# A change to a kernel

A Trainium2 kernel in raw Bass. Each change is traced through the code before it is run; then its result is given, and at the end why.

## The inputs

The reference program's inputs, by name, type and shape:

~~~text
L0_attn_hidden_states: float32 [8, 512, 128]
L0_attn_norm_w: float32 [128]
L0_attn_in_proj_w: float32 [128, 5152]
L0_attn_conv_w: float32 [3072, 4]
L0_attn_conv_b: float32 [3072]
L0_attn_dt_bias: float32 [32]
L0_attn_A_log: float32 [32]
L0_attn_D: float32 [32]
L0_attn_gate_norm_w: float32 [2048]
L0_attn_out_proj_w: float32 [2048, 128]
L0_ffn_ln1_g: float32 [128]
L0_ffn_ln1_b: float32 [128]
L0_ffn_w1: float32 [512, 128]
L0_ffn_b1: float32 [512]
L0_ffn_ln2_g: float32 [512]
L0_ffn_ln2_b: float32 [512]
L0_ffn_w2: float32 [128, 512]
L0_ffn_b2: float32 [128]
~~~

## The kernel

This version passes the check below. Parts that the changes do not touch are left out, as marked.

~~~python
from contextlib import ExitStack
import concourse.bass as bass
from concourse import mybir
F32 = mybir.dt.float32
F32R = mybir.dt.float32r
BF16 = mybir.dt.bfloat16
ALU = mybir.AluOpType
ACT = mybir.ActivationFunctionType
AX_X = mybir.AxisListType.X
P = 128
NB, S, DM = 8, 512, 128
H, HP, G, NS, KW = 32, 64, 8, 64, 4
DI = H * HP
CH = S // P
NCH = NB * CH
UNITS, R = G // 2, 4
SLOTS = UNITS * R
TILES = 10
CONVS = 6
HID = 512
HT = HID // P
EPS = 1e-5
MAGIC = 1.5 * 2.0 ** 23
Z0, X0, B0, C0, DT0 = 0, DI, 2 * DI, 2 * DI + G * NS, 2 * DI + 2 * G * NS
DPROJ = DT0 + H
PLAN = [[2], [3, 4], [0, 1], [5]]
CONV_ORDER = [(q, t) for q in range(UNITS) for r in range(R) for t in PLAN[r]]
NCONV = len(CONV_ORDER)
def tap_numbers():
    found, n = {}, 0
    for q in range(UNITS):
        for r in range(R):
            for shift in range(1, KW):
                for t in PLAN[r]:
                    found[q, t, shift] = n
                    n += 1
    return found
TAP = tap_numbers()
NTAP = len(TAP)
LAG_SSD, LAG_M, LAG_STATE, LAG_Y, LAG_SUM, LAG_VAR, LAG_FACTOR, LAG_NORM, LAG_OUT = 4, 5, 6, 7, 8, 12, 13, 14, 15
QUANT_SLOT = 7
XN_SLOT = 7
XO_SLOT = LAG_OUT
def back(b, n, lag):
    m = n - lag
    while m < 0:
        b, m = b - 1, m + SLOTS
    if isinstance(b, int) and not 0 <= b < NB:
        return None
    return b, m
def following(b):
    return None if isinstance(b, int) and b + 1 >= NB else b + 1
def misc_plan():
    plan = []
    for q in range(UNITS):
        for r in range(R):
            n = 4 * q + r
            plan.append((n, "xt", LAG_SSD, 0))
            plan.append((n, "s", LAG_STATE, 0))
            if r == 0:
                plan.append((n, "var", LAG_VAR, 0))
# ... lines 62 to 70 left out
MISC = misc_plan()
PROJ = [(4 * q + r, t) for q in range(UNITS) for r in range(R) for t in PLAN[r] + ["z"]]
assert len(PROJ) % 2 == 0
def proj_position(n, t):
    return PROJ.index((n, t))
assert len(MISC) % 2 == 0
def build(nc, hid_in, norm_w, in_w, conv_w, conv_b, dt_bias, a_log, d_skip, gnorm_w, out_w,
          ln1_g, ln1_b, w1, b1, ln2_g, ln2_b, w2, b2, out):
    ctx = ExitStack()
    with ctx:
        def sb(name, shape, dt=F32):
            return ctx.enter_context(nc.sbuf_tensor(name, shape, dt))
        def pb(name, shape, dt=F32):
            return ctx.enter_context(nc.psum_tensor(name, shape, dt))
        def sem(name):
            return ctx.enter_context(nc.semaphore(name))
# ... lines 87 to 117 left out
        xn_dram = nc.dram_tensor("xn_scratch", (P, NCH, DM), F32, kind="Internal").ap()
        res_dram = nc.dram_tensor("residual_scratch", (P, NCH, DM), F32, kind="Internal").ap()
        x1_dram = nc.dram_tensor("x1_scratch", (P, NCH, DM), F32, kind="Internal").ap()
# ... lines 121 to 126 left out
        chan = sb("chan", [P, 2 * CONVS - 1, S])
# ... lines 128 to 133 left out
        xw = sb("xw", [P, 2, CH - 1, P])
        hpk = sb("hpk", [P, 2, CH - 1, NS])
        hbd = sb("hbd", [P, 2, CH - 1, P])
        gated = sb("gated", [P, 2, R, S])
        sq = sb("sq", [P, S])
# ... lines 139 to 141 left out
        rtok = sb("rtok", [P, 2 * CH])
        rexp = sb("rexp", [P, 2 * CH, HP])
        ocm = rexp[:, :, :].rearrange("p c d -> p (c d)")
        def xn_of(ring, b):
            return ring[:, bass.ds(b % 2, 1), :].rearrange("p a s -> p (a s)")
        def chan_of(q, t):
            return 0 if t == 0 else 1 + (CONVS - 1) * (q % 2) + t - 1
        bank = [pb(f"bank{i}", [P, S]) for i in range(8)]
        proj_bank, bc_bank, misc_bank, y_bank, out_bank = bank[0:2], bank[2:4], bank[4:6], bank[6], bank[7]
# ... lines 151 to 206 left out
        tap = sem("tap")
        silu_done = sem("silu_done")
        gate_done = sem("gate_done")
        cb_ready = sem("cb_ready")
# ... lines 211 to 218 left out
        cdec_done = sem("cdec_done")
        pend_done = sem("pend_done")
        m_done = sem("m_done")
        s_ready = sem("s_ready")
        hstep = sem("hstep")
        hbd_done = sem("hbd_done")
        y_ready = sem("y_ready")
        skipped = sem("skipped")
        gated_done = sem("gated_done")
# ... lines 228 to 272 left out
        def after(eng, s, per, b, i):
            if isinstance(b, int) and b * per + i + 1 <= 0:
                return
            eng.wait_ge(s, b * per + (i + 1))
        def raw_t(i):
            return work[:, 1024 * i:1024 * i + 1024].rearrange("p (c d) -> p c d", d=DM)
# ... lines 279 to 298 left out
        def ffn_steps(step, loop):
            for i in range(-1, 2):
                step(i, i % 2, i // 2)
            with loop(1, NB // 2 - 1) as k:
                step(k * 2, 0, k)
                step(k * 2 + 1, 1, k)
            for i in range(NB - 2, NB + 2):
                step(i, i % 2, i // 2)
        def there(i, shift):
            return not isinstance(i, int) or 0 <= i + shift < NB
        def reach(eng, s, value, per, more=0):
            if isinstance(value, int) and value * per + more <= 0:
                return
            eng.wait_ge(s, value * per + more)
        def tile_sources(q):
            found = []
            bsrc = raw_w2[:, P * q:P * q + P]
            csrc = raw_w2[:, G * NS + P * q:G * NS + P * q + P]
            found.append((0, (bsrc, lambda w: w[:, q, 0, :])))
            found.append((1, (csrc, lambda w: w[:, q, 1, :])))
            for t0, at in ((2, X0), (CONVS, Z0)):
                src = raw_w[:, at + 512 * q:at + 512 * q + 512].rearrange("p (a r d) -> p r a d", a=2, r=R)
                found.append((t0, (src, lambda w, t0=t0: w[:, q, t0:t0 + R, :].rearrange("p r (a d) -> p r a d", a=2))))
            return found
        NSMALL = 3 + 2 * UNITS * 4 + 4 + 4
        def misc_position(kind, n, k=0):
            return [j for j, x in enumerate(MISC) if x[0] == n and x[1] == kind][k]
        def misc_of(kind, n, k=0):
            return misc_bank[misc_position(kind, n, k) % 2][:, :]
        block = ctx.enter_context(nc.Block())
        @block.sync
        def _(sp):
# ... lines 331 to 335 left out
            with nc.allow_non_contiguous_dma(reason="small parameters"):
# ... lines 337 to 339 left out
                for a in range(2):
                    half = slice(HP * a, HP * a + HP)
                    for q in range(UNITS):
                        sp.dma_start(cw[half, q, 2:CONVS, :],
                                     conv_w[0:DI].rearrange("(q a r p) k -> q a p r k", q=UNITS, a=2, r=R)[q, a]).then_inc(small_loaded, 16)
                        sp.dma_start(cb_bias[half, q, 2:CONVS],
                                     conv_b[0:DI].rearrange("(q a r p) -> q a p r", q=UNITS, a=2, r=R)[q, a]).then_inc(small_loaded, 16)
                        sp.dma_start(gnw[half, R * q:R * q + R],
                                     gnorm_w.rearrange("(q a r p) -> q a p r", q=UNITS, a=2, r=R)[q, a]).then_inc(small_loaded, 16)
                        sp.dma_start(dskip[half, R * q:R * q + R],
                                     d_skip.rearrange("(q a r) -> q a r", q=UNITS, a=2)[q, a:a + 1].broadcast_to([HP, R])).then_inc(small_loaded, 16)
                for t, at in ((0, DI), (1, DI + G * NS)):
                    sp.dma_start(cw[:, :, t, :], conv_w[at:at + G * NS].rearrange("(q p) k -> p q k", p=P)).then_inc(small_loaded, 16)
# ... lines 353 to 357 left out
            for a in range(2):
                src = out_w.rearrange("(q a r p) d -> a p q r d", q=UNITS, a=2, r=R)[a]
                for q in range(UNITS):
                    sp.dma_start(w_out[HP * a:HP * a + HP, R * q:R * q + R, :], src[:, q]).then_inc(wo_loaded, 16)
            for i in range(4):
                sp.wait_ge(resid, i + 1)
# ... lines 364 to 368 left out
            def batch(b):
                if following(b) is not None:
                    sp.wait_ge(xnt_ready, b + 1)
                    sp.dma_start(xn_stage[:, :, :], xn_dram[:, bass.ds((b + 1) * CH, CH), :]).then_inc(staged, 16)
                if not (isinstance(b, int) and b == 0):
                    sp.wait_ge(x1_done, b)
                    sp.dma_start(x1_dram[:, bass.ds((b - 1) * CH, CH), :], r_stage[:, :, :]).then_inc(x1_stored, 16)
                    sp.wait_ge(x1_stored, b * 16)
                if not (isinstance(b, int) and b == NB):
                    sp.dma_start(r_stage[:, :, :], res_dram[:, bass.ds(b * CH, CH), :]).then_inc(res_loaded, 16)
# ... lines 379 to 381 left out
            batch(NB - 1)
            sp.wait_ge(silu_done, NB * NCONV)
            sp.dma_start(qw[:, 0, :].rearrange("p (t d) -> p t d", d=DM), w1.rearrange("(t p) d -> p t d", p=P)).then_inc(q_load, 16)
            sp.dma_start(qw[:, 1, :], w2).then_inc(q_load, 16)
            batch(NB)
            out_v = out.rearrange("b (c p) d -> b p c d", p=P)
            def store(j):
                sp.wait_ge(f_out, j + 1)
                sp.dma_start(out_v[bass.ds(j, 1)].rearrange("b p c d -> p (b c) d"), fres[:, bass.ds(j * CH, CH), :]).then_inc(f_stored, 16)
            def step(i, par, k):
                if there(i, 1):
                    reach(sp, f_xn, i, CH)
                    sp.dma_start(fx[:, 1 - par, :, :], x1_dram[:, bass.ds((i + 1) * CH, CH), :]).then_inc(f_loaded[1 - par], 16)
                if isinstance(i, int) and i == -1:
                    sp.dma_start(bias1[:, :], b1.rearrange("(o h) -> o h", o=1).broadcast_to([P, HID])).then_inc(b_load, 16)
                if isinstance(i, int) and i == 0:
                    sp.dma_start(bias2[:, :], b2.rearrange("(o h) -> o h", o=1).broadcast_to([P, DM])).then_inc(b_load, 16)
                    sp.dma_start(fres, x1_dram).then_inc(b_load, 16)
                if there(i, -2):
                    store(i - 2)
# ... lines 402 to 404 left out
        def _(gp):
# ... lines 406 to 413 left out
            gp.memset(blockones[:, :], 0.0).then_inc(consts, 1)
            gp.memset(hbd[:, :, :, :], 0.0).then_inc(consts, 1)
            gp.wait_ge(consts, 10)
            gp.affine_select(out=ident_b[:, :], in_=ident_b[:, :], compare_op=ALU.not_equal, fill=1.0, base=0,
# ... lines 418 to 428 left out
            for a in range(2):
                gp.wait_ge(consts, 12 + 3 * UNITS + a)
                gp.memset(blockones[HP * a:HP * a + HP, a:a + 1], 1.0).then_inc(consts, 1)
            gp.wait_ge(consts, 26)
            def rsqrt_chain(s, n0, vsum, r1, r2, rr, width):
# ... lines 434 to 459 left out
            def slot(b, n):
                q, r = divmod(n, R)
                if back(b, n, LAG_NORM) is not None:
                    bb, m = back(b, n, LAG_NORM)
                    v = m // R
                    after(gp, rbc_copied, UNITS, bb, v)
                    after(gp, sq_done, SLOTS, bb, m)
                    gp.tensor_tensor(gated[:, v % 2, m % R, :], gated[:, v % 2, m % R, :], rbs[:, :], ALU.mult).then_inc(normed, 1)
                ssd = back(b, n, LAG_M)
                if ssd is not None:
                    bb, m = ssd
                    mq, mr = divmod(m, R)
                    after(gp, xdt_done, SLOTS, bb, m)
                    after(gp, scanned, 2 * SLOTS, bb, 2 * m + 1)
                    after(gp, s_ready, SLOTS, bb, m - 2)
                    for a in range(2):
                        ldec = (lm[:, mr, a, :].rearrange("p (c i) -> p c i", c=CH)[:, 0:CH - 1, P - 1:P]
                                .broadcast_to([P, CH - 1, HP]))
                        gp.tensor_tensor(xw[:, mr % 2, :, HP * a:HP * a + HP],
                                         xdt[:, mr, :].rearrange("p (c d) -> p c d", c=CH)[:, 0:CH - 1, HP * a:HP * a + HP],
                                         ldec, ALU.mult).then_inc(xw_done, 1)
                    after(gp, cb_copied, 2 * UNITS, bb, 2 * mq + 1)
                    after(gp, xw_done, 2 * SLOTS, bb, 2 * m + 1)
                    gp.tensor_tensor(lm[:, mr, :, :], lm[:, mr, :, :], cbs[:, :, :], ALU.mult).then_inc(m_done, 1)
                yy = back(b, n, LAG_SUM)
                if yy is not None and yy[1] % R > 0:
                    bb, m = yy
                    after(gp, sq_done, SLOTS, bb, m)
                    after(gp, ssum_step, 3 * UNITS, bb, 3 * (m // R) + m % R - 2)
                    gp.tensor_tensor(ssum[:, m // R % 2, :], ssum[:, m // R % 2, :], sq[:, :], ALU.add).then_inc(ssum_step, 1)
                if r == 0 and back(b, n, LAG_VAR) is not None:
                    bb, m = back(b, n, LAG_VAR)
                    v = m // R
                    after(gp, var_copied, UNITS, bb, v)
                    after(gp, rexp_done, UNITS, bb, v - 1)
                    gp.tensor_tensor(rtok[:, :], vtok[:, :], neghalf[:, 0:2 * CH], ALU.pow).then_inc(rstd_done, 1)
            for n in range(SLOTS):
                slot(0, n)
            with gp.Fori(1, NB - 1) as b:
                for n in range(SLOTS):
                    slot(b, n)
            for b in (NB - 1, NB):
                for n in range(SLOTS):
                    slot(b, n)
            gp.wait_ge(xo_ready, NB)
            def step(i, par, k):
                if there(i, 1):
                    reach(gp, f_xaggr, i, CH, 2 * CH)
                    gp.tensor_tensor(ve_x, mv_x[:, :, 1], eps_c[:, 0:CH], ALU.add).then_inc(f_xeps, 1)
                    reach(gp, f_xeps, i, 1, 2)
                    reach(gp, f_xn, i, CH, CH)
                    gp.tensor_tensor(r_x, ve_x, neghalf[:, 0:CH], ALU.pow).then_inc(f_xr, 1)
                if there(i, -1):
                    reach(gp, f_haggr, i, CH)
                    gp.tensor_tensor(ve_h, mv_h[:, :, 1], eps_c[:, 0:CH], ALU.add).then_inc(f_heps, 1)
                    reach(gp, f_heps, i, 1)
                    reach(gp, f_nrm, i, CH, -CH)
                    gp.tensor_tensor(r_h, ve_h, neghalf[:, 0:CH], ALU.pow).then_inc(f_hr, 1)
                if isinstance(i, int) and i == 0:
                    gp.wait_ge(b_load, 48)
                    gp.tensor_tensor(fres, fres, bias2[:, :].unsqueeze(1).broadcast_to([P, NCH, DM]), ALU.add).then_inc(f_xb, 1)
            ffn_steps(step, gp.Fori)
        @block.scalar
        def _(act):
            for i in range(4):
                act.wait_ge(cent, i + 1)
                act.activation(raw_t(i), xc[i], ACT.Square).then_inc(sqd, 1)
            act.wait_ge(w_norm, 1)
            act.activation(wdt_hi[:, :], raw_w2[:, DT0 - 4096:DT0 - 4096 + H], ACT.Copy).then_inc(w_split_dt, 1)
            act.wait_ge(w_norm, 2)
            for q in range(UNITS):
                for t0, src in tile_sources(q):
                    act.activation(src[1](w_hi), src[0], ACT.Copy).then_inc(whi, 1)
            for b in range(NB):
                act.wait_ge(xn_t, b + 1)
                if b >= 2:
                    act.wait_ge(dt_mm, b - 1)
                act.activation(xn_hi[:, b % 2, :], bank[b % 2][:, :], ACT.Copy).then_inc(xnhi, 1)
            act.wait_ge(dtstep_v, 2)
            act.activation(aexp[:, :, :], aexp[:, :, :], ACT.Exp).then_inc(dtstep_a, 1)
            act.wait_ge(dtstep_v, 4)
            act.activation(wk[1], wk[1], ACT.Exp, scale=-1.0).then_inc(dtstep_a, 1)
            act.wait_ge(dtstep_v, 20)
            act.activation(wk[4], wk[4], ACT.Exp, scale=-1.0).then_inc(dtstep_a, 1)
            for i in range(NB):
                act.wait_ge(da_t, i + 1)
                act.activation(da_parts[:, S * i:S * i + S], bank[i % 2][0:96, 0:S // 2].bitcast(BF16), ACT.Copy).then_inc(da_copied, 1)
            act.wait_ge(wo_loaded, 16 * 2 * UNITS)
            act.wait_ge(small_loaded, NSMALL * 16)
            for k in range(SLOTS):
                act.activation(w_out[:, k, :], w_out[:, k, :], ACT.Copy, scale=gnw[:, k:k + 1]).then_inc(wo_scaled, 1)
            act.wait_ge(pr_split, 5)
            act.wait_ge(res_stored, 64)
            act.wait_ge(xnt_ready, 1)
            act.activation(xn_hi[:, 0, :], bank[6][:, :], ACT.Copy).then_inc(hi_done, 1)
            def slot(b, n):
                q, r = divmod(n, R)
                real = not (isinstance(b, int) and b == NB)
                if real:
                    for t in PLAN[r]:
                        ci = CONV_ORDER.index((q, t))
                        after(act, proj_ready, NCONV, b, ci)
                        after(act, silu_done, NCONV, b, ci - 4)
                        act.activation(conv[:, ci % 4, :], proj_bank[proj_position(n, t) % 2][:, :], ACT.Identity,
                                       scale=cw[:, q, t, KW - 1:KW], bias=cb_bias[:, q, t:t + 1]).then_inc(acc_init, 1)
                prev = back(b, n, 1)
                if prev is not None:
                    bb, m = prev
                    pq, prr = divmod(m, R)
                    for t in PLAN[prr]:
                        i = CONV_ORDER.index((pq, t))
                        after(act, tap, NTAP, bb, TAP[pq, t, KW - 1])
                        if t == 0:
                            after(act, bt_ready, UNITS, bb, pq - 1)
                            after(act, cb_ready, 2 * UNITS, bb, 2 * (pq - 1) + 1)
                        elif t == 1:
                            after(act, cdec_done, SLOTS, bb, 4 * (pq - 2) + 3)
                        else:
                            after(act, skipped, SLOTS, bb, 4 * (pq - 2) + t - 2)
                        act.activation(chan[:, chan_of(pq, t), :], conv[:, i % 4, :], ACT.Silu).then_inc(silu_done, 1)
                st = back(b, n, LAG_STATE + 1)
                if st is not None:
                    bb, m = st
                    after(act, hstep, 3 * SLOTS, bb, 3 * m + 2)
                    after(act, y_ready, SLOTS, bb, m - 2)
                    for a in range(2):
                        half = slice(HP * a, HP * a + HP)
                        act.activation(hbd[half, m % 2, :, half], hpk[half, m % 2, :, :], ACT.Copy).then_inc(hbd_done, 1)
                yy = back(b, n, LAG_SUM)
                if yy is not None:
                    bb, m = yy
                    after(act, gated_done, SLOTS, bb, m)
                    v = m // R
                    if m % R == 0:
                        after(act, var_ready, UNITS, bb, v - 2)
                        after(act, ssum_step, 3 * UNITS, bb, 3 * v - 1)
                        dst = ssum[:, v % 2, :]
                    else:
                        after(act, ssum_step, 3 * UNITS, bb, 3 * v + m % R - 2)
                        dst = sq[:, :]
                    act.activation(dst, gated[:, v % 2, m % R, :], ACT.Square).then_inc(sq_done, 1)
                if r == 1 and back(b, n, LAG_FACTOR) is not None:
                    bb, m = back(b, n, LAG_FACTOR)
                    v = m // R
                    after(act, rstd_done, UNITS, bb, v)
                    after(act, rbc_ready, UNITS, bb, v - 1)
                    act.activation(rexp[:, :, :], rtok[:, :].unsqueeze(2).broadcast_to([P, 2 * CH, HP]), ACT.Copy).then_inc(rexp_done, 1)
                ssd = back(b, n, LAG_SSD)
                if n == XN_SLOT and following(b) is not None:
                    after(act, xnt_ready, 1, b, 1)
                    act.activation(xn_of(xn_hi, following(b)), misc_of("xn", n), ACT.Copy).then_inc(hi_done, 1)
                if n == XO_SLOT - 1 and back(b, n, SLOTS) is not None:
                    bb, _ = back(b, n, SLOTS)
                    after(act, out_step, SLOTS, bb, SLOTS - 1)
                    after(act, xo_ready, 1, bb, -1)
                    act.activation(ocm[:, :], out_bank[:, :], ACT.Copy).then_inc(out_copied, 1)
                if r == 0 and back(b, n, LAG_VAR) is not None:
                    bb, m = back(b, n, LAG_VAR)
                    v = m // R
                    after(act, var_ready, UNITS, bb, v)
                    after(act, rstd_done, UNITS, bb, v - 1)
                    act.activation(vtok[:, :], misc_of("var", n)[:, 0:2 * CH], ACT.Identity, scale=1.0 / (DI // G),
                                   bias=eps_c[:, 0:1]).then_inc(var_copied, 1)
                if r == 1 and back(b, n, LAG_M) is not None:
                    bb, m = back(b, n, LAG_M)
                    v = m // R
                    after(act, bt_ready, UNITS, bb, v)
                    after(act, s_ready, SLOTS, bb, m - 1)
                    act.activation(bt[:, :, :], misc_of("bt", n).rearrange("p (c d) -> p c d", c=CH), ACT.Copy).then_inc(bt_copied, 1)
                if ssd is not None:
                    bb, m = ssd
                    after(act, z_ready, SLOTS, bb, m)
                    after(act, gated_done, SLOTS, bb, m - 4)
                    act.activation(gate[:, m % R, :], proj_bank[proj_position(n, "z") % 2][:, :], ACT.Silu).then_inc(gate_done, 1)
                if r == 0 and ssd is not None:
                    bb, m = ssd
                    v = m // R
                    for a in range(2):
                        after(act, cb_ready, 2 * UNITS, bb, 2 * v + a)
                        after(act, m_done, SLOTS, bb, m - 1)
                        act.activation(cbs[:, a, :], misc_of("cb", n, a), ACT.Copy).then_inc(cb_copied, 1)
                if r == 1 and back(b, n, LAG_FACTOR) is not None:
                    bb, m = back(b, n, LAG_FACTOR)
                    v = m // R
                    after(act, rbc_ready, UNITS, bb, v)
                    after(act, normed, SLOTS, bb, 4 * v - 1)
                    act.activation(rbs[:, :], misc_of("rbc", n), ACT.Copy).then_inc(rbc_copied, 1)
            for n in range(SLOTS):
                slot(0, n)
            with act.Fori(1, NB - 1) as b:
                for n in range(SLOTS):
                    slot(b, n)
            for b in (NB - 1, NB):
                for n in range(SLOTS):
                    slot(b, n)
                    if (b, n) == (NB, QUANT_SLOT):
                        act.wait_ge(q_load, 32)
                        for k in range(2):
                            act.activation(qt[:, k, :], qw[:, k, :], ACT.Abs, accum_out=qs[:, k:k + 1]).then_inc(q_abs, 1)
            for k in range(2):
                act.wait_ge(q_t, k + 1)
                act.activation((w1t, w2t)[k][:, :], bank[k][:, :], ACT.Copy).then_inc(q_copied, 1)
            def step(i, par, k):
                if there(i, 0):
                    for c in range(CH):
                        reach(act, f_h, i, CH, c + 1)
                        reach(act, f_nt, i, HT, -HT)
                        act.activation(fge[:, par, c, :], fh[:, c, :], ACT.Gelu).then_inc(f_gelu, 1)
                if there(i, 1):
                    reach(act, f_t, i, 1, 2)
                    reach(act, f_mm1, i, CH, CH)
                    act.activation(fxt, bank[0][:, :], ACT.Identity, scale=fg1[:, :], bias=fb1[:, :]).then_inc(f_tcopy, 1)
                if there(i, -1):
# ... lines 673 to 680 left out
        def _(dve):
            V = nc.vector
# ... lines 683 to 721 left out
            def chain(ins):
                nonlocal step
                step += 1
                ins.then_inc(dtstep_v, 1)
                dve.wait_ge(dtstep_v, step)
# ... lines 727 to 754 left out
            dve.wait_ge(dtstep_a, 1)
            w4 = wk[4].rearrange("p (c h) -> p c h", h=H)
            V.tensor_tensor(w4, dt_all[:, :, :], aexp[:, 0:1, :].broadcast_to([P, NCH, H]), ALU.mult).then_inc(dt_aux, 1)
            dve.wait_ge(dt_aux, 2)
            V.tensor_scalar(wk[4], wk[4], 200.0, None, ALU.min).then_inc(dt_aux, 1)
            dve.wait_ge(dt_aux, 3)
            chain(V.tensor_tensor(w4, w4, aexp[:, 1:2, :].broadcast_to([P, NCH, H]), ALU.mult))
            dve.wait_ge(dtstep_a, 3)
            parts = da_split.rearrange("p (c k h) -> p c k h", k=3, h=H)
            w3, w5 = wk[3].rearrange("p (c h) -> p c h", h=H), wk[5].rearrange("p (c h) -> p c h", h=H)
            chain(V.tensor_copy(parts[:, :, 0, :], w4))
            chain(V.tensor_tensor(w5, w4, parts[:, :, 0, :], ALU.subtract))
            chain(V.tensor_copy(parts[:, :, 1, :], w5))
            chain(V.tensor_tensor(w3, w5, parts[:, :, 1, :], ALU.subtract))
            V.tensor_copy(parts[:, :, 2, :], w3).then_inc(da_split_done, 1)
            for i in range(NB):
                dve.wait_ge(pr_t, i + 1)
                for c in range(CH):
                    at = S * i + P * c
                    V.tensor_tensor_scan(prod[:, at:at + P], bank[2 + i % 2][0:H, P * c:P * c + P], zeros[:, :], 1.0,
                                         ALU.mult, ALU.add).then_inc(pr_scan, 1)
            dve.wait_ge(pr_scan, NCH)
            res = work[0:H, 0:4096]
            V.tensor_copy(pr_parts[0:H, :], prod).then_inc(pr_split, 1)
            dve.wait_ge(pr_split, 1)
            V.tensor_tensor(res, prod, pr_parts[0:H, :], ALU.subtract).then_inc(pr_split, 1)
            dve.wait_ge(pr_split, 2)
            V.tensor_copy(pr_parts[H:2 * H, :], res).then_inc(pr_split, 1)
            dve.wait_ge(pr_split, 3)
            V.tensor_copy(prod, pr_parts[H:2 * H, :]).then_inc(pr_split, 1)
            dve.wait_ge(pr_split, 4)
            V.tensor_tensor(pr_parts[2 * H:3 * H, :], res, prod, ALU.subtract).then_inc(pr_split, 1)
            dve.wait_ge(da_copied, NB)
            V.memset(da_parts[:, :].rearrange("p (c i) -> p c i", i=P)[:, :, 0:1], 0.0).then_inc(da_copied, 1)
            dve.wait_ge(hi_done, 1)
            V.tensor_tensor(xn_lo[:, 0, :], bank[6][:, :], xn_hi[:, 0, :].bitcast(F32), ALU.subtract).then_inc(lo_done, 1)
            def slot(b, n):
                q, r = divmod(n, R)
                real = not (isinstance(b, int) and b == NB)
                ssd, state, yy = back(b, n, LAG_SSD), back(b, n, LAG_STATE), back(b, n, LAG_Y)
                def scans():
                    bb, m = ssd
                    after(dve, y_ready, SLOTS, bb, m - 4)
                    for a in range(2):
                        after(dve, bc_ready, 3 * SLOTS, bb, 3 * m + a)
                        V.tensor_tensor_scan(lm[:, m % R, a, :], bc_bank[(3 * m + a) % 2][:, :], ident4[:, :], 0.0,
                                             ALU.mult, ALU.add).then_inc(scanned, 1)
                def x_times_dt():
                    bb, m = ssd
                    mq, mr = divmod(m, R)
                    after(dve, xt_ready, SLOTS, bb, m)
                    dt_b = (dt_all[:, bass.ds(bb * CH, CH), 8 * mq + mr:8 * mq + mr + 5:4]
                            .unsqueeze(3).broadcast_to([P, CH, 2, HP]))
                    V.tensor_tensor(xdt[:, mr, :].rearrange("p (c a d) -> p c a d", c=CH, a=2),
                                    misc_of("xt", n).rearrange("p (c a d) -> p c a d", c=CH, a=2),
                                    dt_b, ALU.mult).then_inc(xdt_done, 1)
                def taps(shift):
                    for t in PLAN[r]:
                        ci, i = CONV_ORDER.index((q, t)), proj_position(n, t)
                        if shift == 1:
                            after(dve, acc_init, NCONV, b, ci)
                        else:
                            after(dve, tap, NTAP, b, TAP[q, t, shift - 1])
                        V.scalar_tensor_tensor(out=conv[:, ci % 4, shift:S], in0=proj_bank[i % 2][:, 0:S - shift],
                                               scalar=cw[:, q, t, KW - 1 - shift:KW - shift],
                                               in1=conv[:, ci % 4, shift:S], op0=ALU.mult, op1=ALU.add).then_inc(tap, 1)
                def state_step(c):
                    bb, m = state
                    sbank = misc_of("s", n)
                    if c == 0:
                        after(dve, s_ready, SLOTS, bb, m)
                        after(dve, hbd_done, 2 * SLOTS, bb, 2 * (m - 2) + 1)
                        V.tensor_copy(hpk[:, m % 2, 0, :], sbank[:, 0:NS]).then_inc(hstep, 1)
                    else:
                        after(dve, hstep, 3 * SLOTS, bb, 3 * m + c - 1)
                        V.scalar_tensor_tensor(out=hpk[:, m % 2, c, :], in0=hpk[:, m % 2, c - 1, :],
                                               scalar=pend[:, m % R, c:c + 1], in1=sbank[:, NS * c:NS * c + NS],
                                               op0=ALU.mult, op1=ALU.add).then_inc(hstep, 1)
                def chunk_products():
                    bb, m = ssd
                    after(dve, bc_ready, 3 * SLOTS, bb, 3 * m + 2)
                    V.tensor_copy(pend[:, m % R, :].unsqueeze(2),
                                  bc_bank[(3 * m + 2) % 2][:, :].rearrange("p (c i) -> p c i", c=CH)[:, :, P - 1:P]).then_inc(pend_done, 1)
                def decay_c():
                    bb, m = ssd
                    V.tensor_tensor(cdec[:, m % R, :], bc_bank[(3 * m + 2) % 2][:, :], chan[:, chan_of(m // R, 1), :],
                                    ALU.mult).then_inc(cdec_done, 1)
                def skip():
                    bb, m = yy
                    v, mr = divmod(m, R)
                    after(dve, y_ready, SLOTS, bb, m)
                    after(dve, out_step, SLOTS, bb, m - 8)
                    V.scalar_tensor_tensor(out=gated[:, v % 2, mr, :], in0=chan[:, chan_of(v, 2 + mr), :],
                                           scalar=dskip[:, m:m + 1], in1=y_bank[:, :],
                                           op0=ALU.mult, op1=ALU.add).then_inc(skipped, 1)
                def times_gate():
                    bb, m = yy
                    v, mr = divmod(m, R)
                    after(dve, gate_done, SLOTS, bb, m)
                    after(dve, skipped, SLOTS, bb, m)
                    V.tensor_tensor(gated[:, v % 2, mr, :], gated[:, v % 2, mr, :], gate[:, mr, :],
                                    ALU.mult).then_inc(gated_done, 1)
                one_tile = len(PLAN[r]) == 1
                if ssd is not None:
                    scans()
                    if not one_tile:
                        x_times_dt()
                if real:
                    taps(1)
                if ssd is not None and one_tile:
                    x_times_dt()
                if real:
                    taps(2)
                if state is not None and one_tile:
                    state_step(0)
                if real:
                    taps(3)
                if state is not None and not one_tile:
                    state_step(0)
                if ssd is not None:
                    chunk_products()
                if state is not None:
                    state_step(1)
                if ssd is not None:
                    decay_c()
                if yy is not None:
                    skip()
                if state is not None:
                    state_step(2)
                if yy is not None:
                    times_gate()
                if n == XN_SLOT and following(b) is not None:
                    after(dve, hi_done, 1, b, 1)
                    V.tensor_tensor(xn_of(xn_lo, following(b)), misc_of("xn", n), xn_of(xn_hi, following(b)).bitcast(F32),
                                    ALU.subtract).then_inc(lo_done, 1)
                if n == XO_SLOT and back(b, n, SLOTS) is not None:
                    bb, _ = back(b, n, SLOTS)
                    after(dve, xo_ready, 1, bb, 0)
                    dve.wait_ge(res_loaded, bb * 16 + 16)
                    xs = r_stage[:, :, :]
                    V.tensor_tensor(xs, misc_of("xo", n).rearrange("p (c d) -> p c d", d=DM), xs, ALU.add).then_inc(x1_done, 1)
            for n in range(SLOTS):
                slot(0, n)
            with dve.Fori(1, NB - 1) as b:
                for n in range(SLOTS):
                    slot(b, n)
            def quantise():
                qn = 0
                def qchain(ins):
                    nonlocal qn
                    qn += 1
                    ins.then_inc(q_step, 1)
                    dve.wait_ge(q_step, qn)
                V.memset(ones, 1.0).then_inc(q_ones, 1)
                dve.wait_ge(q_tot, 1)
                mean, scale, inv = qs[:, 4:6], qs[:, 8:10], qs[:, 12:14]
                qchain(V.tensor_scalar(mean, bank[0][:, 0:2], 1.0 / (HID * DM), EPS, ALU.mult, ALU.max))
                qchain(V.reciprocal(scale, mean))
                qchain(V.reciprocal(inv, scale))
                for k in range(2):
                    w, t = qw[:, k, :], qt[:, k, :]
                    qchain(V.tensor_scalar(t, w, scale[:, k:k + 1], 2.0, ALU.mult, ALU.min))
                    qchain(V.tensor_scalar(t, t, -2.0, MAGIC, ALU.max, ALU.add))
                    qchain(V.tensor_scalar(t, t, MAGIC, None, ALU.subtract))
                    qchain(V.tensor_scalar(t, t, 1.0, -1.0, ALU.min, ALU.max))
                    qchain(V.scalar_tensor_tensor(out=t, in0=t, scalar=inv[:, k:k + 1], in1=w, op0=ALU.mult, op1=ALU.subtract))
                    qchain(V.tensor_tensor(w, w, t, ALU.add))
            for b in (NB - 1, NB):
                for n in range(SLOTS):
                    slot(b, n)
                    if (b, n) == (NB, QUANT_SLOT):
                        quantise()
            dve.wait_ge(xo_ready, NB)
            def step(i, par, k):
                def last_aggr(mv, bn, s):
                    V.bn_aggr(mv[:, CH - 1, :], bn[:, CH - 1, :]).then_inc(s, 1)
                if there(i, 1):
                    for c in range(CH):
                        if c == 0:
                            reach(dve, f_loaded[1 - par], k + par, 16, 16)
                            reach(dve, f_xn, i, CH, CH)
                        else:
                            reach(dve, f_xstats, i, CH, CH + c)
                        V.bn_stats(bn_x[:, c, :], fx[:, 1 - par, c, :]).then_inc(f_xstats, 1)
                        if c > 0:
                            V.bn_aggr(mv_x[:, c - 1, :], bn_x[:, c - 1, :]).then_inc(f_xaggr, 1)
                    reach(dve, f_xstats, i, CH, 2 * CH)
                    if not there(i, 0):
                        last_aggr(mv_x, bn_x, f_xaggr)
                if there(i, 0):
                    for c in range(CH):
                        reach(dve, f_mm1, i, CH, c + 1)
                        reach(dve, f_gelu, i, CH, c + 1 - CH)
                        if isinstance(i, int) and i == 0:
                            dve.wait_ge(b_load, 16)
                        V.tensor_tensor(fh[:, c, :], h_bank[c][:, :], bias1[:, :], ALU.add).then_inc(f_h, 1)
                        if c == 0 and there(i, 1):
                            last_aggr(mv_x, bn_x, f_xaggr)
                if there(i, -1):
                    for c in range(CH):
                        reach(dve, f_gelu, i, CH, c + 1 - CH)
                        reach(dve, f_hstats, i, CH, c - CH)
                        if c == 0:
                            reach(dve, f_nrm, i, CH, -CH)
                        V.bn_stats(bn_h[:, c, :], fge[:, 1 - par, c, :]).then_inc(f_hstats, 1)
                        if c > 0:
                            V.bn_aggr(mv_h[:, c - 1, :], bn_h[:, c - 1, :]).then_inc(f_haggr, 1)
                    reach(dve, f_hstats, i, CH)
                if there(i, 1):
                    reach(dve, f_xr, i, 1, 2)
                    reach(dve, f_t, i, 1, 1)
                    for c in range(CH):
                        V.tensor_scalar(fxn[:, c, :], fx[:, 1 - par, c, :], mv_x[:, c, 0:1], r_x[:, c:c + 1],
                                        ALU.subtract, ALU.mult).then_inc(f_xn, 1)
                        if c == 0 and there(i, -1):
                            last_aggr(mv_h, bn_h, f_haggr)
                elif there(i, -1):
                    last_aggr(mv_h, bn_h, f_haggr)
                if there(i, -2):
                    reach(dve, f_mm2, i, 1, -1)
                    dve.wait_ge(f_xb, 1)
# ... lines 976 to 984 left out
        def _(pe):
            MM, TR = nc.tensor.matmul, nc.tensor.transpose
            pe.wait_ge(consts, 26)
            pe.wait_ge(w_split_dt, 2)
            def dt_products(b):
                pe.wait_ge(xnlo, b + 1)
                for c in range(CH):
                    dst = bank[2 + b // 4][:, H * (CH * (b % 4) + c):H * (CH * (b % 4) + c + 1)]
                    tok = slice(P * c, P * c + P)
                    MM(dst, xn_hi[:, b % 2, tok], wdt_hi[:, :], start=True, stop=False)
                    MM(dst, xn_lo[:, b % 2, tok], wdt_hi[:, :], start=False, stop=False)
                    last = MM(dst, xn_hi[:, b % 2, tok], wdt_lo[:, :], start=False, stop=True)
                last.then_inc(dt_mm, 1)
# ... lines 998 to 1028 left out
            def misc_free(b, n, kind, k=0):
                at = misc_position(kind, n, k)
                bb = b
                while True:
# ... lines 1033 to 1037 left out
                    pn, pkind, lag, pk = MISC[at]
                    who = back(bb, pn, lag) if pkind != "xn" else following(bb)
                    if who is not None:
                        break
# ... lines 1042 to 1051 left out
                elif pkind == "s":
                    after(pe, hstep, 3 * SLOTS, wb, 3 * wm + 2)
                elif pkind == "var":
                    after(pe, var_copied, UNITS, wb, wm // R)
# ... lines 1056 to 1059 left out
            def proj_free(b, i):
                bb = b
                while True:
# ... lines 1063 to 1067 left out
                    pn, pt = PROJ[i]
                    who = back(bb, pn, LAG_SSD if pt == "z" else 0)
                    if who is not None:
                        break
                if pt == "z":
                    after(pe, gate_done, SLOTS, *who)
                else:
                    after(pe, tap, NTAP, bb, TAP[pn // R, pt, KW - 1])
            def transpose_xn(src, dst):
                for c in range(CH):
                    last = TR(dst[:, P * c:P * c + P], src[:, c, :], ident)
                last.then_inc(xnt_ready, 1)
            transpose_xn(xc[0], bank[6])
            def project(b, n, t, who):
# ... lines 1082 to 1085 left out
                out_b = proj_bank[i % 2][:, :]
                tile = (m // R, CONVS + m % R) if t == "z" else (q, t)
                wh, wl = w_hi[:, tile[0], tile[1], :], w_lo[:, tile[0], tile[1], :]
                if (q, t) == CONV_ORDER[0]:
                    after(pe, lo_done, 1, b, 0)
                hi, lo = xn_of(xn_hi, bb), xn_of(xn_lo, bb)
                MM(out_b, wh, hi, start=True, stop=False)
                MM(out_b, wh, lo, start=False, stop=False)
                MM(out_b, wl, hi, start=False, stop=True).then_inc(z_ready if t == "z" else proj_ready, 1)
            def spread(bb, m, k):
                i = 3 * m + k
                pm, pk = divmod(i - 2, 3)
                if pk < 2:
                    after(pe, scanned, 2 * SLOTS, bb, 2 * pm + pk)
                else:
                    after(pe, cdec_done, SLOTS, bb, pm)
                first = (0, P, HP)[k]
                MM(bc_bank[i % 2][:, :], sel[:, m, first:first + P], (pr_parts if k == 2 else da_parts)[:, bass.ds(bb * S, S)],
                   start=True, stop=True).then_inc(bc_ready, 1)
            def slot(b, n):
# ... lines 1106 to 1108 left out
                if ssd is not None:
                    bb, m = ssd
                    mq, mr = divmod(m, R)
                    after(pe, silu_done, NCONV, bb, CONV_ORDER.index((mq, 2 + mr)))
                    misc_free(b, n, "xt")
                    for c in range(CH):
                        last = TR(misc_of("xt", n)[:, P * c:P * c + P], chan[:, chan_of(mq, 2 + mr), P * c:P * c + P], ident)
                    last.then_inc(xt_ready, 1)
                if real:
                    for t in PLAN[r]:
                        project(b, n, t, (b, n))
                st = back(b, n, LAG_STATE)
                if st is not None:
                    bb, m = st
                    after(pe, xw_done, 2 * SLOTS, bb, 2 * m + 1)
                    after(pe, bt_copied, UNITS, bb, m // R)
                    misc_free(b, n, "s")
                    for a in range(2):
                        half = slice(HP * a, HP * a + HP)
                        for c in range(CH - 1):
                            last = MM(misc_of("s", n)[half, NS * c:NS * c + NS], bt[:, c, half], xw[:, m % 2, c, half],
                                      start=True, stop=True)
                    last.then_inc(s_ready, 1)
# ... lines 1132 to 1138 left out
                if ssd is not None:
                    spread(*ssd, 2)
                yy = back(b, n, LAG_Y)
                if yy is not None:
                    bb, m = yy
                    mr = m % R
                    after(pe, m_done, SLOTS, bb, m)
                    after(pe, hbd_done, 2 * SLOTS, bb, 2 * m + 1)
                    after(pe, cdec_done, SLOTS, bb, m)
                    after(pe, skipped, SLOTS, bb, m - 1)
                    for c in range(CH):
                        tok = slice(P * c, P * c + P)
                        if c > 0:
                            MM(y_bank[:, tok], hbd[:, m % 2, c - 1, :], cdec[:, mr, tok], start=True, stop=False)
                        for a in range(2):
                            half = slice(HP * a, HP * a + HP)
                            last = MM(y_bank[half, tok], xdt[:, mr, P * c + HP * a:P * c + HP * a + HP], lm[:, mr, a, tok],
                                      start=(c == 0), stop=True)
                    last.then_inc(y_ready, 1)
                if r == 0 and back(b, n, LAG_VAR) is not None:
                    bb, m = back(b, n, LAG_VAR)
# ... lines 1160 to 1174 left out
                if r == 0 and ssd is not None:
                    bb, m = ssd
                    v = m // R
                    after(pe, silu_done, NCONV, bb, CONV_ORDER.index((v, 1)))
                    for a in range(2):
                        half = slice(HP * a, HP * a + HP)
                        misc_free(b, n, "cb", a)
                        for c in range(CH):
                            tok = slice(P * c, P * c + P)
                            last = MM(misc_of("cb", n, a)[:, tok], chan[half, 0, tok], chan[half, chan_of(v, 1), tok],
                                      start=True, stop=True)
                        last.then_inc(cb_ready, 1)
# ... lines 1187 to 1253 left out
_INS = ["L0_attn_hidden_states", "L0_attn_norm_w", "L0_attn_in_proj_w", "L0_attn_conv_w", "L0_attn_conv_b",
# ... lines 1255 to 1257 left out
def kernel(**inputs):
# ... lines 1259 to 1263 left out
    for name in _INS:
        a = _np.ascontiguousarray(inputs[name])
        arrays[f"in_{name}"] = a
        args.append(nc.dram_tensor(f"in_{name}", a.shape, mybir.dt.from_np(a.dtype), kind="ExternalInput").ap())
    out = nc.dram_tensor("out_tokens", (NB, S, DM), F32, kind="ExternalOutput").ap()
# ... lines 1269 to 1272 left out
~~~

## The check

Each version is built for the chip and then run in the instruction-level simulator with its race detector on. The run must end, and the outputs must be finite and agree with the reference within bounds. A version can fail by a data race, a semaphore race, a deadlock, NaN or inf, wrong values, a read of memory that it has not written, or a refusal by the build. The simulator fills memory that was never written with NaN and refuses most reads of bytes that still belong to an earlier tile.

## Change 1, to the kernel above

~~~diff
--- before.py
+++ after.py
@@ -555,6 +555,14 @@
             def slot(b, n):
                 q, r = divmod(n, R)
                 real = not (isinstance(b, int) and b == NB)
+                st = back(b, n, LAG_STATE + 1)
+                if st is not None:
+                    bb, m = st
+                    after(act, hstep, 3 * SLOTS, bb, 3 * m + 2)
+                    after(act, y_ready, SLOTS, bb, m - 2)
+                    for a in range(2):
+                        half = slice(HP * a, HP * a + HP)
+                        act.activation(hbd[half, m % 2, :, half], hpk[half, m % 2, :, :], ACT.Copy).then_inc(hbd_done, 1)
                 if real:
                     for t in PLAN[r]:
                         ci = CONV_ORDER.index((q, t))
@@ -577,14 +585,6 @@
                         else:
                             after(act, skipped, SLOTS, bb, 4 * (pq - 2) + t - 2)
                         act.activation(chan[:, chan_of(pq, t), :], conv[:, i % 4, :], ACT.Silu).then_inc(silu_done, 1)
-                st = back(b, n, LAG_STATE + 1)
-                if st is not None:
-                    bb, m = st
-                    after(act, hstep, 3 * SLOTS, bb, 3 * m + 2)
-                    after(act, y_ready, SLOTS, bb, m - 2)
-                    for a in range(2):
-                        half = slice(HP * a, HP * a + HP)
-                        act.activation(hbd[half, m % 2, :, half], hpk[half, m % 2, :, :], ACT.Copy).then_inc(hbd_done, 1)
                 yy = back(b, n, LAG_SUM)
                 if yy is not None:
                     bb, m = yy
@@ -863,30 +863,30 @@
                     taps(1)
                 if ssd is not None and one_tile:
                     x_times_dt()
+                if state is not None and not one_tile:
+                    state_step(0)
                 if real:
                     taps(2)
-                if state is not None and one_tile:
-                    state_step(0)
+                if state is not None:
+                    state_step(0 if one_tile else 1)
                 if real:
                     taps(3)
-                if state is not None and not one_tile:
-                    state_step(0)
+                if state is not None:
+                    state_step(1 if one_tile else 2)
                 if ssd is not None:
                     chunk_products()
-                if state is not None:
-                    state_step(1)
+                if state is not None and one_tile:
+                    state_step(2)
                 if ssd is not None:
                     decay_c()
                 if yy is not None:
                     skip()
-                if state is not None:
-                    state_step(2)
-                if yy is not None:
-                    times_gate()
                 if n == XN_SLOT and following(b) is not None:
                     after(dve, hi_done, 1, b, 1)
                     V.tensor_tensor(xn_of(xn_lo, following(b)), misc_of("xn", n), xn_of(xn_hi, following(b)).bitcast(F32),
                                     ALU.subtract).then_inc(lo_done, 1)
+                if yy is not None:
+                    times_gate()
                 if n == XO_SLOT and back(b, n, SLOTS) is not None:
                     bb, _ = back(b, n, SLOTS)
                     after(dve, xo_ready, 1, bb, 0)
~~~

### Trace

1. Hunks, in the diff's order.
 - ACT `slot`, first hunk: the `hbd` copy (LAG_STATE + 1 = 7; waits `hstep`, `y_ready`; increments `hbd_done`) is now first in the slot, before `acc_init` and Silu.
 - ACT, second hunk: the same block leaves its place after the Silu loop. Its waits travel with it.
 - DVE `slot`: `state_step(1)` and `state_step(2)` run earlier, in two-tile slots `state_step(0)` too (`hpk`, misc bank, `hstep`), and `times_gate` follows the xn subtraction. No shape or index changes.

2. Do the moved state steps keep their inputs? `state_step(0)` still has `after(dve, s_ready, ...)` and `after(dve, hbd_done, ..., 2 * (m - 2) + 1)`; steps 1 and 2 still wait on `hstep`. One-tile slots run 0, 1, 2 around `taps(3)` and `chunk_products`; two-tile slots run 0 before `taps(2)`, then 1 and 2. Each runs once, in order. `pend` for m is written at slot m+4, read at m+6 and rewritten at m+8, so no reader meets the wrong generation.

3. Can ACT's earlier wait make a cycle? ACT slot 10 copies m=3 and needs `hstep` 3*3+2, from DVE slot 9. DVE slot 9 needs `acc_init` of slot 9, `s_ready` for m=3 from PE slot 9, and `hbd_done` for m=1 from ACT slot 8. None is ACT slot 10. `y_ready` for m=1 comes from PE slot 8, which needs `hbd_done` for m=1, again ACT slot 8. The first copy, at slot 7, has a negative `y_ready` target and skips that wait. The printed waits point backwards; `misc_free` and `proj_free` are partly left out.

4. Is an `hbd` or `hpk` buffer reused early? Writing `hbd[m % 2]` follows `y_ready` m-2; rewriting `hpk[m % 2]` follows `hbd_done` for m-2. Both waits remain, whatever the new order.

5. `times_gate` keeps `gate_done` and `skipped`. The xn subtraction keeps `hi_done` and touches `xn_lo`, not `gated`. That swap is independent.

6. Who relied on `hbd_done` coming after Silu? `decay_c` reads `chan[:, chan_of(m // R, 1), :]` with no `silu_done` wait of its own. Tile (v,1) belongs to slot 4v+2, and its Silu runs in ACT slot 4v+3. `decay_c` for m=4v runs in DVE slot 4v+4. In a real slot, `taps(1)` first waits on `acc_init` of slot 4v+4, which ACT issues after that Silu. The Trainium skill's PSUM page calls the ScalarE queue strict FIFO, with engine-attached updates firing on completion. For v=0,1,2 this closes it, and for v=3 the next slot is (b+1, 0).

7. At (NB, 0), `real` is false, so `taps(1)` and its wait are absent. There m=12, v=3, and tile (3,1) gets its Silu in ACT slot (NB-1, 15). Before the change, `state_step(0)` at (NB,0), with m=10, waited on `hbd_done` for m=8. That copy ran in ACT slot 15 after the Silu loop, so the wait covered tile (3,1). Now it precedes that loop and covers nothing of it.

8. Does another wait replace it? Before `decay_c`, DVE waits on `y_ready` 8 (PE slot 15, reaching the same `hbd_done`), `bc_ready`, `xt_ready` 12 (PE waits on Silu of (3,2), older), and `s_ready` 10 (`xw_done`, `bt_copied`). GP issues `xw` of slot 15 before its `sq_done` wait for m=7. The PE `cb` block waits on Silu of (3,1), but it comes after `spread(*ssd, 2)`, whose `bc_ready` releases `decay_c`. `skip` and its `y_ready` come after `decay_c`.

9. One candidate remains. The z projection for m=12 is PROJ position 1; the prior user of its bank is position 39, (15,"z"), so `proj_free` would wait on `gate_done` for m=11, raised in ACT slot 15 after Silu. If z is issued before `spread(*ssd, 2)`, that closes the pair. The z call is in omitted lines of PE `slot`, so its place is not shown. ACT takes the gate after var and bt.

10. Other positions at NB: slot 1 waits on `hbd_done` for m=9, from ACT slot (NB,0), after slot 15's Silu. Only one `decay_c` is exposed.

11. Weighing: no deadlock, unwritten read or operand fault appears. The printed lines leave the ACT write of `chan` tile (3,1) and the DVE read at (NB,0) unordered, unless the unseen z call orders them. The forecast is a data race on `chan`, with that omission as the doubt.

Verdict before the run: it fails with a data race (chance of passing: 40 in 100).

### Result

The version failed with a data race.

~~~text
RaceCondition: Single-core race (core 0)
READ(chan) without proper synchronization with prior op WRITE(chan) which is Activation instruction #1118, but this READ is only synchronized with Activation instructions through #1116.
Prior Instruction I-2716 : ACT Activation wait:S[cdec_done]>=120 out=[dt.float32@chan_set+3072:[[5632, 128], [1, 512]]] in=[dt.float32@conv_set+1024:[[2048, 128], [1, 512]], 0, 1, 0] func=ActivationFunctionType.Silu  update:S[silu_done]++1
Current Instruction I-5159 : DVE TensorTensor out=[dt.float32@cdec_set:[[2048, 128], [1, 512]]] in=[dt.float32@bank2_set:[[512, 128], [1, 512]], dt.float32@chan_set+3072:[[5632, 128], [1, 512]]] op=AluOpType.mult  update:S[cdec_done]++1
~~~

## Trying a fix

Steps 6 to 8 found this. The write's `cdec_done` target 120 is 7 * 16 + 8, tile (3,1) at b = 7; offset 3072 is chan slot 6. The read, from bank2 into offset 0, fits m=12. A repair must give `decay_c` its own `silu_done` wait, 7 * 24 + 23 = 191 there.

~~~diff
--- before.py
+++ after.py
@@ -838,4 +838,5 @@
                 def decay_c():
                     bb, m = ssd
+                    after(dve, silu_done, NCONV, bb, CONV_ORDER.index((m // R, 1)))
                     V.tensor_tensor(cdec[:, m % R, :], bc_bank[(3 * m + 2) % 2][:, :], chan[:, chan_of(m // R, 1), :],
                                     ALU.mult).then_inc(cdec_done, 1)
~~~

Every `decay_c` now follows the Silu of the tile it reads, in real slots and at NB alike. The awaited Silu belongs to ACT slot 4v+3, at least one slot before the read, and its printed waits need only older DVE work, so no cycle appears. The remaining risk is another reader that leaned on the old places of `hbd_done` or `hstep`, perhaps in omitted lines; the printed PE readers of `chan` have their own `silu_done` waits. Chance of passing: 87 in 100.

The patched version passed the check.

The patched version passing confirms that the fault was the unordered `decay_c` read after the Silu of tile (3,1); it was not run on a chip. The try's "must" is too strong: with the `hbd` copy back after the Silu loop, the old cover through `hbd_done` would hold again, but that takes back part of the change. The patch cures it and keeps all moved blocks. DVE now waits at (NB,0) for the Silu it needs. The same wait for m=13, 14 and 15 repeats what the one for m=12 has settled, and in real slots `acc_init` already covers it, so it orders nothing new there. No printed line shows another place to mend.

## Why change 1 failed

The deciding rule comes from the code, with the Trainium skill's overview: engines order only through semaphores, and an increment covers only what its engine finished before it and what that engine had waited for by then, directly or through a chain of waits. `taps(1)` lent its cover through `acc_init` in real slots, and `state_step(0)` lent it through `hbd_done` at (NB,0). `decay_c` had no wait of its own for the tile. A chip could read stale `chan` values too (not run).

The trace in hindsight. Steps 6 to 8 hold and decided it: the message has the pair they named. Step 9 rested on left-out lines, the place of the z call in PE `slot`. The message settles that doubt: no such order reached the reader. The `misc_free` and `proj_free` caveat of step 3 is eased: the patched version, with the same moved blocks, ended its run. Step 10's single exposed `decay_c` agrees with the one pair reported, but the patch puts the wait in every `decay_c`, so its pass does not test that count.

To carry over. When a semaphore-raising block is moved earlier on an in-order queue, list which reads and writes of other engines used its increment, directly or through a chain of waits, as proof that the instructions it now precedes had finished. Check the drain trip separately, where `if real:` removes the waits that cover the other trips.
